# A change to a kernel

A Trainium2 kernel in raw Bass. Each change is traced through the code before it is run; then its result is given, and at the end why.

## The inputs

The reference program's inputs, by name, type and shape:

~~~text
L0_attn_hidden_states: float32 [2, 1024, 256]
L0_attn_Wqkv_w: float32 [4096, 256]
L0_attn_Wqkv_b: float32 [4096]
L0_attn_lambda_q1: float32 [128]
L0_attn_lambda_k1: float32 [128]
L0_attn_lambda_q2: float32 [128]
L0_attn_lambda_k2: float32 [128]
L0_attn_subln_w: float32 [256]
L0_attn_out_w: float32 [256, 2048]
L0_attn_out_b: float32 [256]
L0_ffn_W1: float32 [1024, 256]
L0_ffn_W2: float32 [256, 1024]
L0_ffn_W3: float32 [1024, 256]
L1_attn_Wq: float32 [256, 256]
L1_attn_bq: float32 [256]
L1_attn_Wk: float32 [256, 256]
L1_attn_bk: float32 [256]
L1_attn_Wv: float32 [256, 256]
L1_attn_bv: float32 [256]
L1_attn_Wo: float32 [256, 256]
L1_attn_bo: float32 [256]
L1_ffn_w12: float32 [8, 256, 256]
L1_ffn_w3: float32 [8, 256, 128]
L1_ffn_router_w: float32 [8, 256]
L1_ffn_expert_bias: float32 [8]
L1_ffn_sw1: float32 [1024, 256]
L1_ffn_sw2: float32 [1024, 256]
L1_ffn_sw3: float32 [256, 1024]
~~~

## The kernel

This version passes the check below. Parts that the changes do not touch are left out, as marked.

~~~python
from contextlib import ExitStack
import numpy as np
import concourse.bass as bass
from concourse import mybir
F32 = mybir.dt.float32
F32R = mybir.dt.float32r
BF16 = mybir.dt.bfloat16
ACT = mybir.ActivationFunctionType
ALU = mybir.AluOpType
AX = mybir.AxisListType
P = 128
B, T, HID = 2, 1024, 256
NT = T // P
KC = HID // P
HALF = 512
EPS = 1e-5
D0 = 128
GROUPS0 = 4
HEADS0 = 8
E0 = 2 * D0
LAMBDA_INIT = float(0.8 - 0.6 * np.exp(-0.3 * 1))
SCALE0 = float(D0 ** -0.5)
PROJ0 = 2 * D0 + 2 * 2 * D0 + E0
UNITS0 = 12
SPLIT_STEPS = (8, 9, 10, 11)
# ... lines 26 to 30 left out
K_PAIRS, Q_PAIRS = 4, 3
STACK_LOADS = 8
FIRST_LOADS = 6
PIECES1 = 24
RING1 = 3
PT_COLS = 12 * 512
A_FREE = 1024
GROUPS_V, ROUNDS_V = 5, 2
MAX_ROW = 32
SCALE1 = float(D1 ** -0.5)
CH_F0, CH_SHARED, CH_ROUTED = 8, 8, 8
EXPERTS = 8
CHUNKS = CH_F0 + CH_SHARED + CH_ROUTED
QUAD = 4
FFN_COLS = 2 * KC * P + HID
def build(nc, d):
    with ExitStack() as ctx:
        program(nc, d, ctx)
def program(nc, d, ctx):
    def sem(name):
        return ctx.enter_context(nc.semaphore(name))
    def sb(name, shape, dt=F32, scope=ctx):
        return scope.enter_context(nc.sbuf_tensor(name, shape, dt))
    ps = [ctx.enter_context(nc.psum_tensor(f"ps{i}", [P, 2 * HALF], F32)) for i in range(4)]
    ring = [ps[0][:, 0:HALF], ps[0][:, HALF:], ps[1][:, 0:HALF], ps[1][:, HALF:]]
    xt_bank = [ps[2][:, 0:HALF], ps[2][:, HALF:], ps[3][:, 0:HALF], ps[3][:, HALF:]]
    X = sb("X", [P, NT, HID])
# ... lines 58 to 83 left out
        lam_exp = sb("lam_exp", [P, 2], F32, s)
        hada_raw = sb("hada_raw", [P, P], F32, s)
        hada = sb("hada", [P, P], F32R, s)
        w2a = sb("w2a", [P, CH_F0, HID], F32, s)
        w2b = sb("w2b", [P, CH_F0, HID], F32, s)
        w2_h = sb("w2_h", [P, CH_F0, HID], F32R, s)
        w2_l = sb("w2_l", [P, CH_F0, HID], F32R, s)
    with ExitStack() as s:
        O = sb("O", [P, NT, 4, E0], F32, s)
        ssq = sb("ssq", [P, 2 * STEPS0], F32, s)
        orms = sb("orms", [P, 2, STEPS0], F32, s)
        orstd = sb("orstd", [P, STEPS0], F32, s)
        K_h = sb("K_h", [P, 2, T], F32R, s)
        K_l = sb("K_l", [P, 2, T], F32R, s)
        Q_h = sb("Q_h", [P, 2, 2, T], F32R, s)
        Q_l = sb("Q_l", [P, 2, 2, T], F32R, s)
        V_h = sb("V_h", [P, NT, E0], F32R, s)
        V_l = sb("V_l", [P, NT, E0], F32R, s)
        with ExitStack() as r:
            ones = sb("ones", [HEADS1, T], F32, r)
            zeros = sb("zeros", [2, T], F32, r)
        E1 = [sb(f"E1_{i}", [P, T], F32, s) for i in range(2)]
        E2 = [sb(f"E2_{i}", [P, T], F32, s) for i in range(2)]
        with ExitStack() as r:
            Xn = sb("Xn", [P, NT, HID], F32, r)
        PT_h = [sb(f"PT_h{i}", [P, T], F32R, s) for i in range(2)]
        PT_l = [sb(f"PT_l{i}", [P, T], F32R, s) for i in range(2)]
        nmax = sb("nmax", [P, 4, 2], F32, s)
        lsum = sb("lsum", [P, 4, 2], F32, s)
        rsum = sb("rsum", [P, 8, 2], F32, s)
        mixc = sb("mixc", [P, 4], F32, s)
        sq_junk = sb("sq_junk", [P, E0], F32, s)
        Wo_raw = sb("Wo_raw", [P, 4, HID], F32, s)
        Wo_h = sb("Wo_h", [P, 4, HID], F32R, s)
        Wo_l = sb("Wo_l", [P, 4, HID], F32R, s)
        with ExitStack() as r:
            ramp = sb("ramp", [HEADS1, T], F32, r)
            ramp_hl = sb("ramp_hl", [HEADS1, 2, T], F32R, r)
        On = [sb(f"On{i}", [P, 2, E0], F32, s) for i in range(2)]
        OT_h = [sb(f"OT_h{i}", [P, 4, P], F32R, s) for i in range(2)]
        OT_l = [sb(f"OT_l{i}", [P, 4, P], F32R, s) for i in range(2)]
    s = ctx
    Vs = sb("Vs", [P, NT, HEADS1, 32], F32, s)
    causal = sb("causal", [P, HALF], BF16, s)
    nmax1_cols = sb("nmax1_cols", [P, NT, P], F32R, s)
    Wv_raw = sb("Wv_raw", [P, 2, KC, HID], F32, s)
    Wv_h = sb("Wv_h", [P, 2, KC, HID], F32R, s)
    Wv_l = sb("Wv_l", [P, 2, KC, HID], F32R, s)
    Rw_raw = sb("Rw_raw", [P, KC, P], F32, s)
    Rw_h = sb("Rw_h", [P, KC, P], F32R, s)
    Rw_l = sb("Rw_l", [P, KC, P], F32R, s)
    Fw_raw = [sb(f"Fw_raw{i}", [P, FFN_COLS], F32, s) for i in range(2)]
    with ExitStack() as s:
        Fw_h = [sb(f"Fw_h{i}", [P, FFN_COLS], F32R, s) for i in range(QUAD)]
        Fw_l = [sb(f"Fw_l{i}", [P, FFN_COLS], F32R, s) for i in range(QUAD)]
        silu_g = [sb(f"silu_g{i}", [P, HALF], F32, s) for i in range(2)]
        Hf = [sb(f"Hf{i}", [P, T], F32, s) for i in range(2)]
        H_h = [sb(f"H_h{i}", [P, T], F32R, s) for i in range(2)]
        H_l = [sb(f"H_l{i}", [P, T], F32R, s) for i in range(2)]
        LG = Hf[0]
        sc = sb("sc", [P, NT, EXPERTS], F32, s)
        sel = sb("sel", [P, NT, EXPERTS], F32, s)
        ta = sb("ta", [P, NT, EXPERTS], F32, s)
        tb = sb("tb", [P, NT, EXPERTS], F32, s)
        comb = sb("comb", [P, NT, EXPERTS], F32, s)[:]
        oh = sb("oh", [P, NT, EXPERTS], F32, s)[:]
        tm = sb("tm", [P, NT], F32, s)
    with ExitStack() as s:
        QK_h = sb("QK_h", [P, 4, T], F32R, s)
        QK_l = sb("QK_l", [P, 4, T], F32R, s)
        PT = sb("PT", [P, PT_COLS], F32, s)
        QS = sb("QS", [P, 2 * Q_PAIRS, T], F32R, s)
        KS = sb("KS", [P, K_PAIRS, T], F32R, s)
        nmax1 = sb("nmax1", [P, NT, 2], F32, s)
        nmax1_part = sb("nmax1_part", [P, 2, NT // 2, 2], F32, s)
        rsum1 = sb("rsum1", [P, 4, 4], F32, s)
        with ExitStack() as r:
            Wb_raw = sb("Wb_raw", [P, KC, 4 * P], F32, r)
            Wb_h = sb("Wb_h", [P, KC, 4 * P], F32R, r)
            Wb_l = sb("Wb_l", [P, KC, 4 * P], F32R, r)
        O1 = sb("O1", [P, NT, HID], F32, s)
        masked = sb("masked", [P, RING1, HALF], F32, s)
        OTs = Wv_raw[:].rearrange("p a c n -> p (a c n)")[:, 0:HALF]
        O1T_h, O1T_l = QS[:, 0:KC], QS[:, KC:2 * KC]
    const_in = sem("const_in")
    w2_in = sem("w2_in")
    x_in = sem("x_in")
    out_done = sem("out_done")
    wa_in = sem("wa_in")
    ba_in = sem("ba_in")
    wo_in = sem("wo_in")
    w2_out = sem("w2_out")
    fw_in = [sem("fw_in0"), sem("fw_in1")]
    wb_in = sem("wb_in")
    wv_in = sem("wv_in")
    rw_in = sem("rw_in")
    pre_dve = sem("pre_dve")
    pre_act = sem("pre_act")
    pre_pe = sem("pre_pe")
    pre_hi = sem("pre_hi")
    w2_ready = sem("w2_ready")
    z_done = sem("z_done")
    ln_st = sem("ln_st")
    ln_ag = sem("ln_ag")
    ln_sd = sem("ln_sd")
    ln_rs = sem("ln_rs")
    ln_done = sem("ln_done")
    xt_ps = sem("xt_ps")
    xt_hi = sem("xt_hi")
    xt_lo = sem("xt_lo")
    xb_done = sem("xb_done")
    wa_scaled = sem("wa_scaled")
    ba_scaled = sem("ba_scaled")
    wa_hi = sem("wa_hi")
    wa_lo = sem("wa_lo")
    pj_mm = sem("pj_mm")
    pj_hi = sem("pj_hi")
    pj_dve = sem("pj_dve")
    v_hi = sem("v_hi")
    v_lo = sem("v_lo")
    s_ready = [sem("s_ready0"), sem("s_ready1")]
    nmax_ready = [sem("nmax_ready0"), sem("nmax_ready1")]
    exp_done = [sem("exp_done0"), sem("exp_done1")]
    rsum_ready = sem("rsum_ready")
    mix_ready = sem("mix_ready")
    mix_scaled = sem("mix_scaled")
    p_ready = sem("p_ready")
    pt_ps = sem("pt_ps")
    pt_hi = sem("pt_hi")
    pt_lo = sem("pt_lo")
    pv_done = sem("pv_done")
    o_done = sem("o_done")
    sq_done = sem("sq_done")
    wo_scaled = sem("wo_scaled")
    wo_hi = sem("wo_hi")
    wo_lo = sem("wo_lo")
    or_var = sem("or_var")
    or_act = sem("or_act")
    or_done = sem("or_done")
    on_done = sem("on_done")
    ot_ps = sem("ot_ps")
    ot_hi = sem("ot_hi")
    ot_lo = sem("ot_lo")
    y_mm = sem("y_mm")
    y_added = sem("y_added")
    y_zero = sem("y_zero")
    y_bank = sem("y_bank")
    y_taken = sem("y_taken")
    fw_hi = sem("fw_hi")
    fw_lo = sem("fw_lo")
    gate_mm = sem("gate_mm")
    up_mm = sem("up_mm")
    silu_done = sem("silu_done")
    gu_used = sem("gu_used")
    h_hi = sem("h_hi")
    h_lo = sem("h_lo")
    down_mm = sem("down_mm")
    rw_hi = sem("rw_hi")
    rw_lo = sem("rw_lo")
    lg_mm = sem("lg_mm")
    lg_copy = sem("lg_copy")
    lg_t = sem("lg_t")
# ... lines 246 to 248 left out
    wv_hi = sem("wv_hi")
    wv_lo = sem("wv_lo")
    v1_mm = sem("v1_mm")
    v1_done = sem("v1_done")
    vb_done = sem("vb_done")
    wb_hi = sem("wb_hi")
    wb_lo = sem("wb_lo")
    ramp_in = sem("ramp_in")
    rows_ready = sem("rows_ready")
    rows_out = sem("rows_out")
    u_mm = sem("u_mm")
    u_hi = sem("u_hi")
    u_lo = sem("u_lo")
    ks_in = [sem(f"ks_in{i}") for i in range(K_PAIRS)]
    qs_in = [sem(f"qs_in{i}") for i in range(Q_PAIRS)]
    a_ready = sem("a_ready")
    a_used = sem("a_used")
    nm_both = sem("nm_both")
    nm_hi = sem("nm_hi")
    nm_lo = sem("nm_lo")
    nt_ps = sem("nt_ps")
    n_done = sem("n_done")
    t_ready = sem("t_ready")
    t_used = sem("t_used")
    pv1_done = sem("pv1_done")
    ots_done = sem("ots_done")
    o_ps = sem("o_ps")
    rs1_done = sem("rs1_done")
    k_first = sem("k_first")
    q_first = sem("q_first")
    o1_done = sem("o1_done")
    o1t_ps = sem("o1t_ps")
    o1t_hi = sem("o1t_hi")
    o1t_lo = sem("o1t_lo")
    y1_mm = sem("y1_mm")
    def pass3(pe, out, a_h, a_l, b_h, b_l, start, stop, **kw):
        nc.tensor.matmul(out, a_h, b_h, start=start, stop=False, **kw)
        nc.tensor.matmul(out, a_h, b_l, start=False, stop=False, **kw)
        return nc.tensor.matmul(out, a_l, b_h, start=False, stop=stop, **kw)
    def tile(i, n=P):
        return slice(i * n, (i + 1) * n)
    def key_span(i):
        w = (i + 1) * P
        return [(a, min(w, a + HALF)) for a in range(0, w, HALF)]
    def v_tiles(s):
        return (2 * s, 2 * s + 1) if s < 2 else (s + 2,) if s + 2 < NT else ()
    def out_bank(t, alone):
        return ps[2 if alone and t % 2 else 3][:, HALF:]
    def root_cols(a, half):
        return a.rearrange("p (h t) -> p h t", h=2)[:, :, tile(half, NT // 2)]
    def v_bank(t):
        return ps[3 - t % 2][:, HALF:HALF + E0]
    def tail0(last):
        u = [("u", i) for i in range(UNITS0)]
        if last:
            return [("t", STEPS0 - 2), ("v", STEPS0 - 3), ("t", STEPS0 - 1), ("v", STEPS0 - 2), ("r", 0), ("o", 0),
                    ("v", STEPS0 - 1)]
        return [("t", STEPS0 - 2), *u[0:2], ("v", STEPS0 - 3), *u[2:4], ("t", STEPS0 - 1), ("v", STEPS0 - 2), ("r", 0),
                *u[4:9], ("v", STEPS0 - 1), *u[9:10], ("r", 1), *u[10:]]
    def out0(s, late):
        t = 2 * (s - NT) + 1
        if s == NT - 1:
            return [] if late else [("t", 0)]
        if not NT <= s < NT + NT // 2:
            return []
        return [("t", i) for i in (t + late,) if i < NT] + [("y", t - 1 + late)]
    def bank1(i):
        return ps[i // 2][:, tile(i % 2, HALF)]
    def slot1(p):
        order = """a0 a1 t0 a2 a3 w4 a4 c0 a5 t1 a6 t2 a7 t3 a8 t4 a9 o0 t5 a10 v0 t6 m0 t7 a11 t8 a12
                   t9 a13 t10 a14 n0 a15 t11 t12 t13 a16 a17 v1 a18 t14 a19 t15 a20 t16 a21 t17 t18 a22
                   a23 t19 v2 t20 v3 t21 m1 t22 t23 n1""".split()
        tokens = [(x.rstrip("0123456789"), int(x.lstrip("abcdefghijklmnopqrstuvwxyz"))) for x in order]
        late = (("w", GROUPS_V - 1), ("c", 0), ("o", 0))
        if p == 0:
            return [t for t in tokens if t not in late]
        if p == PAIRS1 - 1:
            return [t for t in tokens if t[0] not in ("a", "m", "n")]
        return list(late) if p == PAIRS1 else tokens
    FIRST1 = [(x.rstrip("0123456789"), int(x.lstrip("abcdefghijklmnopqrstuvwxyzVU"))) for x in
              """U0 U1 V0 V1 V2 V3 U2 U3 U4 U5 U6 U7 a0 a1 V4 a2 a3 V5 a4 a5 V6 a6 a7 V7 m0 a8 a9 a10 a11 n0
                 a12 a13 a14 a15 a16 a17 a18 a19 a20 a21 a22 a23 m1 n1""".split()]
    def unit1_bank(n):
        return bank1(n // 4 * 4 + n % 2)
    def value1_bank(t):
        return bank1(2 + t // 4 * 4 + t % 2)[:, 0:HID]
    def unit1(n):
        return 2 * (n // 4) + n % 2, n // 2 % 2
    def quads(eng, n, body):
        if n > 2:
            with eng.Fori(0, n - 1) as q:
                body(q, False)
        else:
            body(0, False)
        body(n - 1, True)
    def a_piece(j):
        n, k = (j // 4, j % 4) if j < 8 else (j % 2, 4 + (j - 8) // 2)
        i, a = (k, 0) if k < 4 else (4 + (k - 4) // 2, (k - 4) % 2 * HALF)
        return n, i, a, min((i + 1) * P, a + HALF)
    def t_piece(j):
        kb, n, half = (j // 4, j // 2 % 2, j % 2) if j < 16 else (4 + (j - 16) // 2, j % 2, 1)
        return n, kb, half, max(half * HALF, kb * P), (half + 1) * HALF
    T_INDEX = {t_piece(j)[:3]: j for j in range(PIECES1)}
    def v_round(r):
        found = []
        for c in range(4):
            todo = [(kb, n, q) for kb in range(NT) for n, q in ((0, c), (1, 3 - c)) if kb <= 2 * q + 1]
            found.append((c, *todo[r]))
        return found
    def v_group(k):
        return [m for r in range(k * ROUNDS_V, (k + 1) * ROUNDS_V) for m in v_round(r)]
    def v_last(p, j):
        n, kb, half = t_piece(j)[:3]
        return GROUPS_V * p + max(k for k in range(GROUPS_V) for c, b_, n_, q in v_group(k) if (b_, n_, q // 2) == (kb, n, half))
    PT_AT, PT_FREE = {}, {}
    owner, at = {}, 0
    for p in range(PAIRS1):
        for j in range(PIECES1):
            a, z = t_piece(j)[3:]
            at = at if at + z - a <= PT_COLS else 0
            blocks = range(at // P, (at + z - a) // P)
            PT_AT[p, j] = at
            PT_FREE[p, j] = max((v_last(*owner[i]) for i in blocks if i in owner), default=None)
            owner.update((i, (p, j)) for i in blocks)
            at += z - a
    LN_B = 4 * NT
    UNITS_IT = UNITS0 + NT
    R_B = 20
    STORES = 4
    TAKES = NT // 2 * (EXPERTS + 1)
    CONSTS = 8
    FILLS = 9
    block = ctx.enter_context(nc.Block())
    @block.sync
    def _(sp):
        def load_wa(g):
            sp.dma_start(Wa_raw[:], d["wa"][g]).then_inc(wa_in, 16)
        def load_ba(g):
            sp.dma_start(ba[:], d["ba"][g]).then_inc(ba_in, 16)
            sp.dma_start(bva[:], d["bva"][g].partition_broadcast(P)).then_inc(ba_in, 16)
        def load_key_rows(b, p, cols, done):
            half, slot = p // 4, p % K_PAIRS
            for h in (2 * p, 2 * p + 1):
                at, heads = h % 2 * SLOT1, slice(h % 8 * D1, h % 8 * D1 + D1)
                for row, src in ((at, QK_h), (at + D1, QK_h), (at + LOW_K1, QK_l)):
                    sp.dma_start(KS[row:row + D1, slot, cols].bitcast(F32),
                                 src[heads, 2 * half + 1, cols].bitcast(F32)).then_inc(done, 16)
        def load_key_ramps(p, done):
            for h in (2 * p, 2 * p + 1):
                at = h % 2 * SLOT1 + MAX_ROW
                sp.dma_start(KS[at:at + 4, p % K_PAIRS].bitcast(F32), d["krows"][h]).then_inc(done, 16)
        def load_keys(b, p):
            if p == 0:
                sp.wait_ge(filled, FILLS * b + FILLS)
                sp.nop(nofuse=True)
            if p >= K_PAIRS:
                sp.wait_ge(t_ready, PIECES1 * (PAIRS1 * b + p - K_PAIRS + 1))
            load_key_ramps(p, ks_in[p % K_PAIRS] if p else k_first)
            if p == 0:
                load_query_ones(0, q_first)
                for h in range(2):
                    sp.wait_ge(u_lo, 8 * b + 2 * h + 2)
                    load_key_rows(b, p, tile(h, HALF), ks_in[0] if h else k_first)
                    load_query_rows(b, p, tile(h, HALF), qs_in[0] if h else q_first)
                return
            if p == 4:
                sp.wait_ge(u_lo, 8 * b + 8)
            load_key_rows(b, p, slice(0, T), ks_in[p % K_PAIRS])
            load_queries(b, p)
        def load_query_rows(b, p, cols, done):
            half, slot = p // 4, p % Q_PAIRS
            for h in (2 * p, 2 * p + 1):
                at, heads = h % 2 * SLOT1, slice(h % 8 * D1, h % 8 * D1 + D1)
                for row, src in ((at, QK_h), (at + D1, QK_l), (at + LOW_K1, QK_h)):
                    sp.dma_start(QS[row:row + D1, 2 * slot + h % 2, cols].bitcast(F32),
                                   src[heads, 2 * half, cols].bitcast(F32)).then_inc(done, 16)
        def load_query_ones(p, done):
            for h in range(2):
                at = h * SLOT1 + MAX_ROW
                sp.dma_start(QS[at:at + 4, 2 * (p % Q_PAIRS) + h].bitcast(F32), d["qrows"]).then_inc(done, 16)
        def load_first_queries(b, h):
            if h == 0:
                load_query_ones(0, q_first)
            sp.wait_ge(u_lo, 8 * b + 2 * h + 2)
            sp.nop(nofuse=True)
            load_query_rows(b, 0, tile(h, HALF), qs_in[0] if h else q_first)
        def load_queries(b, p):
            if p >= Q_PAIRS:
                sp.wait_ge(t_ready, PIECES1 * (PAIRS1 * b + p - Q_PAIRS + 1))
                sp.nop(nofuse=True)
            load_query_ones(p, qs_in[p % Q_PAIRS])
            if p == 4:
                sp.wait_ge(u_lo, 8 * b + 8)
                sp.nop(nofuse=True)
            load_query_rows(b, p, slice(0, T), qs_in[p % Q_PAIRS])
        def load_chunk(b, c, j, down):
            cc = b * CHUNKS + c
            sp.wait_ge(fw_lo, cc + 1)
            sp.dma_start(Fw_raw[j % 2][:, 0:2 * KC * P], d["fa"][c]).then_inc(fw_in[j % 2], 16)
            sp.dma_start(Fw_raw[j % 2][:, 2 * KC * P:], down).then_inc(fw_in[j % 2], 16)
        def load_x(b):
            sp.dma_start(Xn[:], d["x"][b].rearrange("(t p) n -> p t n", p=P)).then_inc(x_in, 16)
# ... lines 451 to 505 left out
    def _(pe):
# ... lines 507 to 519 left out
        def wait_xt(b, k, h=1):
            pe.wait_ge(xt_lo, LN_B // 2 * b + 4 * k + 2 * h + 2)
# ... lines 522 to 539 left out
        def out_transpose(it, t, alone=False):
            pe.wait_ge(on_done, NT * it + t + 1)
            if t >= (2 if alone else 1):
                pe.wait_ge(ot_lo, NT * it + t - (1 if alone else 0))
            for c in range(4):
                mm = nc.tensor.transpose(out_bank(t, alone)[:, tile(c)], On[t % 2][:, c // 2, tile(c % 2)],
                                         ident[:])
            mm.then_inc(ot_ps, 1)
        def out_product(it, t):
            if t == 0:
                pe.wait_ge(wo_lo, it + 2)
            pe.wait_ge(ot_lo, NT * it + t + 1)
            for c in range(4):
                mm = pass3(pe, ring[t % 2 * 2 + 1][:, 0:HID], OT_h[t % 2][:, c, :], OT_l[t % 2][:, c, :], Wo_h[:, c, :],
                           Wo_l[:, c, :], c == 0, c == 3)
            mm.then_inc(y_mm, 1)
        def attn0_group(b, g, out, last):
            it = b * GROUPS0 + g
            def project_out(s, late):
                for kind, t in out0(s, late) if out else ():
                    if kind == "t":
                        out_transpose(it - 1, t)
                    else:
                        if t >= 2:
                            pe.wait_ge(y_added, 3 * NT * b + NT * (g - 1) + t - 1)
                        out_product(it - 1, t)
            def scores(n):
                h, i = n // NT, n % NT
                if out and n == NT + NT // 2:
                    pe.wait_ge(y_added, 3 * NT * b + NT * g)
                if n == 0:
# ... lines 571 to 580 left out
            def weigh_values(n):
                i = n % NT
                if n < NT:
                    pe.wait_ge(v_lo, NT * it + n + 1)
                pe.wait_ge(pt_lo, STEPS0 * it + n + 1)
                if n >= 1:
                    pe.wait_ge(o_done, STEPS0 * it + n)
                for kb in range(i + 1):
                    mm = pass3(pe, ps[3][:, 0:E0], PT_h[n % 2][:, tile(kb)], PT_l[n % 2][:, tile(kb)], V_h[:, kb, :], V_l[:, kb, :],
                               kb == 0, kb == i)
                mm.then_inc(pv_done, 1)
            def transpose_p(n):
                pe.wait_ge(p_ready, STEPS0 * it + n + 1)
                if n >= 1:
                    pe.wait_ge(pt_lo, STEPS0 * it + n)
                if n == NT // 2:
                    pe.wait_ge(pj_dve, UNITS_IT * it + UNITS_IT)
                for kb in range(n % NT + 1):
                    mm = nc.tensor.transpose(ps[2][:, tile(kb)], E1[n % 2][:, tile(kb)], ident[:])
                mm.then_inc(pt_ps, 1)
# ... lines 601 to 616 left out
            for kind, n in tail0(last):
                if kind == "u":
                    if n % 2 == 0 and n < 4:
                        pe.wait_ge(exp_done[n // 2], STEPS0 * it + STEPS0)
                    project0(it + 1, n)
# ... lines 622 to 627 left out
        def attn0_out(b):
            it = b * GROUPS0 + GROUPS0 - 1
            for t in range(NT):
                if t + 1 < NT:
                    out_transpose(it, t + 1, True)
                if t >= 2:
                    pe.wait_ge(z_done, LN_B * b + t - 1)
                out_product(it, t)
        def gate_up(b, c, j, layer=None):
            cc = b * CHUNKS + c
            pe.wait_ge(fw_lo, cc + 3)
            for h in range(2):
                if layer == 0:
                    transpose_x(b, 1, h)
                    wait_xt(b, 1, h)
                pe.wait_ge(gu_used, 2 * cc + h + 1)
                for k, ready in ((0, gate_mm), (1, up_mm)):
                    for kc in range(KC):
                        w, n = tile(k * KC + kc), tile(h, HALF)
                        mm = pass3(pe, ps[2 + h][:, tile(k, HALF)], Fw_h[j][:, w], Fw_l[j][:, w],
                                   XT_h[:, kc, n], XT_l[:, kc, n], kc == 0, kc == KC - 1)
                    mm.then_inc(ready, 1)
        def down(b, c, j, expert=None):
            cc = b * CHUNKS + c
            w = slice(2 * KC * P, FFN_COLS)
            for t in range(NT):
                if t % 4 == 0:
                    pe.wait_ge(h_lo, 2 * cc + t // 4 + 5)
                if expert is not None and t % 2 == 0:
                    pe.wait_ge(y_taken, TAKES * b + NT // 2 * (expert + 1) + t // 2 + 1)
                mm = pass3(pe, ring[t // 2][:, tile(t % 2, HID)], H_h[j % 2][:, tile(t)], H_l[j % 2][:, tile(t)],
                           Fw_h[j][:, w], Fw_l[j][:, w], expert is not None, True, skip_group_check=True)
                if t in (1, 3, 5):
                    mm.then_inc(y_bank, 1)
            mm.then_inc(down_mm, 1)
        def ffn(b, layer, c0, shared, routed):
            def body(q, last, expert=None):
                for j in range(QUAD):
                    c = q * QUAD + (c0 + j)
                    if not (last and j == QUAD - 1):
                        gate_up(b, c + 1, (j + 1) % QUAD)
                    if j == 0 and expert is None:
                        pe.wait_ge(y_zero, 3 * b + 2 * layer + 1)
                    down(b, c, j, None if expert is None else expert + j)
            gate_up(b, c0, 0, layer)
            if routed:
                with pe.Fori(0, shared // QUAD) as q:
                    body(q, False)
                with pe.Fori(0, routed // QUAD - 1) as q:
                    body(q + shared // QUAD, False, q * QUAD)
                body(shared // QUAD + routed // QUAD - 1, True, routed - QUAD)
            else:
                quads(pe, shared // QUAD, body)
        def values1(b, t):
            if t == 0:
                pe.wait_ge(wv_lo, b + 1)
            if t % 4 >= 2:
                pe.wait_ge(v1_done, NT * b + t - 1)
            for c in range(KC):
                mm = pass3(pe, value1_bank(t), XT_h[:, c, tile(t)], XT_l[:, c, tile(t)], Wv_h[:, 0, c, :],
                           Wv_l[:, 0, c, :], c == 0, c == KC - 1)
            mm.then_inc(v1_mm, 1)
        def project1(b, n):
            if n == 0:
                pe.wait_ge(wb_lo, b + 1)
            if n % 4 >= 2:
                pe.wait_ge(u_lo, 8 * b + n - 1)
            r, h = unit1(n)
            w, x = tile(r // 2 + r % 2 * 2), tile(h, HALF)
            for c in range(KC):
                mm = pass3(pe, unit1_bank(n), Wb_h[:, c, w], Wb_l[:, c, w], XT_h[:, c, x], XT_l[:, c, x], c == 0, c == KC - 1)
            mm.then_inc(u_mm, 1)
        def score_piece(b, p, j):
            n, i, a, z = a_piece(j)
            if p == j == 0:
                for done in (k_first, q_first):
                    pe.wait_ge(done, 16 * STACK_LOADS * (b + 1))
            if j == (0 if p else 8):
                for ring, done in ((K_PAIRS, ks_in), (Q_PAIRS, qs_in)):
                    first = FIRST_LOADS if p % ring == 0 else STACK_LOADS
                    batch = first + STACK_LOADS * (len(range(p % ring, PAIRS1, ring)) - 1)
                    pe.wait_ge(done[p % ring], 16 * (batch * b + first + STACK_LOADS * (p // ring)))
            if p == 0 and j == 2:
                pe.wait_ge(v1_done, NT * b + 3)
            pe.wait_ge(a_used, PIECES1 * (PAIRS1 * b + p) + j + 1 - RING1 + A_FREE)
            mm = nc.tensor.matmul(bank1(j % RING1)[:, 0:z - a], QS[:, 2 * (p % Q_PAIRS) + n, tile(i)],
                                  KS[:, p % K_PAIRS, a:z], start=True, stop=True)
            mm.then_inc(a_ready, 1)
        def max_rows(b, p, half):
            G = PAIRS1 * b + p
            pe.wait_ge(nm_lo, 2 * G + half + 1)
            if half == 0 and p == 0:
                pe.wait_ge(v1_done, NT * b + NT)
            if half == 1:
                pe.wait_ge(n_done, 4 * G + 2)
            elif p >= 2:
                pe.wait_ge(o1_done, G - 1)
            for i in range(4):
                mm = nc.tensor.transpose(bank1(7)[:, tile(i)], nmax1_cols[:, 4 * half + i, :].bitcast(F32), ident[:])
            mm.then_inc(nt_ps, 1)
        def attn1_pair(b, p):
            G = PAIRS1 * b + p
            def score_piece_t(j):
                n, kb, half, a, z = t_piece(j)
                if j in (0, 1, 3):
                    pe.wait_ge(n_done, 4 * G + (1, 3, 3, 4)[j])
                if p == 0 and j < RING1:
                    pe.wait_ge(*((v1_done, NT * b + 4), (u_lo, 8 * b + 7), (u_lo, 8 * b + 8))[j])
                pe.wait_ge(t_used, PIECES1 * G + j + 1)
                bank, base = bank1(RING1 + j % RING1), z - HALF
                mm = nc.tensor.matmul(bank[:, a - base:], KS[:, p % K_PAIRS, tile(kb)], QS[:, 2 * (p % Q_PAIRS) + n, a:z],
                                      start=True, stop=True)
                if a == kb * P:
                    mm = nc.tensor.matmul(bank[:, a - base:a - base + P], mask_r[:], ident_r[:], start=False, stop=True,
                                          skip_group_check=True)
                mm.then_inc(t_ready, 1)
            def weigh_values(p, k):
                G = PAIRS1 * b + p
                last = max(T_INDEX[n, kb, q // 2] for c, kb, n, q in v_group(k))
                pe.wait_ge(t_used, PIECES1 * G + last + 1 + RING1)
                if k == 0:
                    pe.wait_ge(ots_done, G + 1)
                if k == 0 and p == 0:
                    pe.wait_ge(vb_done, NT * b + NT)
                for c, kb, n, q in v_group(k):
                    cut = P if kb == 2 * q + 1 else 0
                    j = T_INDEX[n, kb, q // 2]
                    at = PT_AT[p, j] + q * 2 * P - t_piece(j)[3]
                    mm = nc.tensor.matmul(bank1(6)[32 * c:32 * c + 32, n * 2 * P + cut:(n + 1) * 2 * P],
                                          Vs[:, kb, 2 * p + n, :], PT[:, at + cut:at + 2 * P], start=kb == 0 and n == 0, stop=True,
                                          skip_group_check=True, tile_position=(0, 32 * c))
                mm.then_inc(pv1_done, 1)
            def output(G):
                pe.wait_ge(ots_done, G + 2)
                if p < PAIRS1:
                    pe.wait_ge(n_done, 4 * G + 8)
                else:
                    pe.wait_ge(o1_done, G)
                for blk in range(4):
                    mm = nc.tensor.transpose(bank1(7)[:, tile(blk)], OTs[:, tile(blk)], ident[:])
                mm.then_inc(o_ps, 1)
            for kind, n in slot1(p):
                if kind == "a":
                    score_piece(b, p + 1, n)
                elif kind == "t":
                    score_piece_t(n)
                elif kind == "n":
                    max_rows(b, p + 1, n)
                elif kind == "v":
                    weigh_values(p, n)
                elif kind == "w":
                    weigh_values(p - 1, n)
                elif kind == "o":
                    output(G - 1)
        def attn1_out(b):
            pe.wait_ge(o1_done, PAIRS1 * b + PAIRS1)
            for j in range(NT // 2):
                for c in range(KC):
                    for r in range(2):
                        mm = nc.tensor.transpose(xt_bank[j][:, c * 2 * P + r * P:c * 2 * P + (r + 1) * P],
                                                 O1[:, 2 * j + r, tile(c)], ident[:])
                mm.then_inc(o1t_ps, 1)
            for t in range(NT):
                pe.wait_ge(o1t_lo, 4 * b + t // 2 + 1)
# ... lines 792 to 852 left out
    def _(act):
        def x_parts(b, k, h):
            for j in (2 * h, 2 * h + 1):
                act.wait_ge(xt_ps, LN_B // 2 * b + 4 * k + j + 1)
                nc.scalar.copy(XT_h[:, :, tile(j, 2 * P)], xt_bank[j].rearrange("p (c n) -> p c n", c=KC)).then_inc(xt_hi, 1)
        def ln_sqrt(b, k, h):
            act.wait_ge(ln_ag, LN_B * b + NT * k + 4 * h + 4)
            nc.scalar.activation(sd[:, tile(h, 4)], mv[:, tile(h, 4), 1], ACT.Sqrt, bias=eps_col[:]).then_inc(ln_sd, 1)
        def split_wa(it, i):
            if i == 0:
                act.wait_ge(wa_in, 16 * it + 16)
                q = slice(2 * D0, UNITS0 // 2 * D0)
                nc.scalar.mul(Wa_raw[:, :, q], Wa_raw[:, :, q], SCALE0).then_inc(wa_scaled, 1)
                act.wait_ge(wa_scaled, it + 1)
            part = (slice(None), i // 2, tile(i % 2, PROJ0 // 2))
            nc.scalar.copy(Wa_h[part], Wa_raw[part]).then_inc(wa_hi, 1)
        def scale_ba(it):
            act.wait_ge(ba_in, 32 * it + 32)
            nc.scalar.mul(ba[:, 2:6], ba[:, 2:6], SCALE0).then_inc(ba_scaled, 1)
            act.wait_ge(ba_scaled, it + 1)
        def take0(it, u):
            if u < UNITS0:
                act.wait_ge(pj_mm, UNITS_IT * it + u + 1)
                dst = K_h[:, u // 2, tile(u % 2, HALF)] if u < 4 else \
                    Q_h[:, (u - 4) // 4, (u - 4) // 2 % 2, tile(u % 2, HALF)]
                nc.scalar.activation(dst, ring[u % 4], ACT.Identity, bias=ba[:, u // 2:u // 2 + 1]).then_inc(pj_hi, 1)
        def out_root(it, half):
            act.wait_ge(or_var, 2 * it + half + 1)
            nc.scalar.activation(root_cols(orms[:, 1], half), root_cols(orms[:, 0], half), ACT.Sqrt).then_inc(or_act, 1)
        def out_high(it, t, alone=False):
            if t >= 2:
                act.wait_ge(y_mm, NT * it + t - 1)
            act.wait_ge(ot_ps, NT * it + t + 1)
            nc.scalar.copy(OT_h[t % 2][:], out_bank(t, alone).rearrange("p (c n) -> p c n", c=4)).then_inc(ot_hi, 1)
        def attn0_group(b, g, out, last):
            it = b * GROUPS0 + g
            def project_out(s, late):
                for kind, t in out0(s, late) if out else ():
                    if kind == "t":
                        out_high(it - 1, t)
            def high(n):
                w = (n % NT + 1) * P
                act.wait_ge(pt_ps, STEPS0 * it + n + 1)
                if n >= 2:
                    act.wait_ge(pv_done, STEPS0 * it + n - 1)
                nc.scalar.copy(PT_h[n % 2][:, 0:w], ps[2][:, 0:w]).then_inc(pt_hi, 1)
            def squares(n):
                act.wait_ge(o_done, STEPS0 * it + n + 1)
                act.wait_ge(sq_done, STEPS0 * it + n + 1)
                nc.scalar.activation(sq_junk[:].unsqueeze(1), O[:, n % NT, bass.ds(g % 2 * 2 + n // NT, 1), :], ACT.Square,
                                     accum_out=ssq[:, bass.ds(g % 2 * STEPS0 + n, 1)]).then_inc(sq_done, 1)
            for s in range(STEPS0):
# ... lines 905 to 909 left out
                for m, e in ((0, E1[s % 2]), (1, E2[s % 2])):
                    if m == 1 and s != NT:
                        project_out(s, 0)
                    act.wait_ge(nmax_ready[m], STEPS0 * it + s + 1)
# ... lines 914 to 945 left out
        def attn0_out(b):
            it = b * GROUPS0 + GROUPS0 - 1
            for t in range(1, NT):
                out_high(it, t, True)
                if t == 1:
                    out_root(it, 1)
                if t == NT // 2:
                    ffn_split(b, 0, 0)
        def ffn_split(b, c, j):
            cc = b * CHUNKS + c
            act.wait_ge(fw_in[j % 2], b * (CHUNKS * 16) + (c + (2 - j % 2)) * 16)
            nc.scalar.copy(Fw_h[j][:], Fw_raw[j % 2][:]).then_inc(fw_hi, 1)
        def ffn(b, c0, chunks):
            def body(q, last):
                for j in range(QUAD):
                    c = q * QUAD + (c0 + j)
                    cc = b * CHUNKS + c
                    if not (last and j == QUAD - 1):
                        ffn_split(b, c + 1, (j + 1) % QUAD)
                    act.wait_ge(down_mm, cc + 1)
# ... lines 966 to 972 left out
        def split_wb(it):
            act.wait_ge(wb_in, 16 * it + 16)
            nc.scalar.copy(Wb_h[:], Wb_raw[:]).then_inc(wb_hi, 1)
        def project1(b, n):
            r, h = unit1(n)
            act.wait_ge(u_mm, 8 * b + n + 1)
            nc.scalar.activation(QK_h[:, r, tile(h, HALF)], unit1_bank(n), ACT.Identity, bias=bb[:, r:r + 1]).then_inc(u_hi, 1)
        def max_rows(b, p, half):
            act.wait_ge(nt_ps, 2 * (PAIRS1 * b + p) + half + 1)
            for n in range(2):
                rows = slice(n * SLOT1 + MAX_ROW, n * SLOT1 + MAX_ROW + 2)
                nc.scalar.copy(QS[rows, 2 * (p % Q_PAIRS) + n, tile(half, HALF)], bank1(7)[rows]).then_inc(n_done, 1)
        def attn1_pair(b, p):
            G = PAIRS1 * b + p
            for kind, n in slot1(p):
                if kind == "t":
# ... lines 989 to 992 left out
                    act.wait_ge(t_ready, PIECES1 * G + n + 1)
                    nc.scalar.activation(PT[:, PT_AT[p, n]:PT_AT[p, n] + z - a], bank1(RING1 + n % RING1)[:, at:], ACT.Exp,
                                         scale=SCALE1).then_inc(t_used, 1)
                elif kind == "n":
# ... lines 997 to 1000 left out
        def attn1_out(b):
            for j in range(NT // 2):
                act.wait_ge(o1t_ps, 4 * b + j + 1)
                nc.scalar.copy(O1T_h[:, :, tile(j, 2 * P)],
                               xt_bank[j].rearrange("p (c n) -> p c n", c=KC)).then_inc(o1t_hi, 1)
        def router(b):
            act.wait_ge(lg_t, b + 1)
            nc.scalar.activation(ta[:], ps[1][:].rearrange("p (t n) -> p t n", t=NT)[:, :, 0:EXPERTS], ACT.Exp,
                                 scale=-1.0).then_inc(sig_exp, 1)
# ... lines 1010 to 1020 left out
        with act.Fori(0, B) as b:
# ... lines 1022 to 1038 left out
            for kind, n in FIRST1:
# ... lines 1040 to 1043 left out
                elif kind == "V":
                    act.wait_ge(v1_mm, NT * b + n + 1)
                    nc.scalar.copy(Vs[:, n, :, 0:D1], value1_bank(n).rearrange("p (h e) -> p h e", h=HEADS1)).then_inc(v1_done, 1)
                elif kind == "n":
                    max_rows(b, 0, n)
# ... lines 1049 to 1064 left out
    def _(dve):
        def x_parts(b, k, h):
            for j in (2 * h, 2 * h + 1):
                dve.wait_ge(xt_hi, LN_B // 2 * b + 4 * k + j + 1)
                n = tile(j, 2 * P)
                nc.vector.tensor_tensor(XT_l[:, :, n], xt_bank[j].rearrange("p (c n) -> p c n", c=KC),
                                        XT_h[:, :, n].bitcast(F32), ALU.subtract).then_inc(xt_lo, 1)
        def residual(b, k, t, y):
            return nc.vector.tensor_tensor(X[:, t, :], y, X[:, t, :], ALU.add)
        def stats(b, k, t):
            dve.wait_ge(z_done, LN_B * b + NT * k + t + 1)
            nc.vector.bn_stats(st[:, t, :], X[:, t, :]).then_inc(ln_st, 1)
        def moments(b, k, h):
            dve.wait_ge(ln_st, LN_B * b + NT * k + 4 * h + 4)
            dve.nop(nofuse=True)
            for t in range(4 * h, 4 * h + 4):
                nc.vector.bn_aggr(mv[:, t, :], st[:, t, :]).then_inc(ln_ag, 1)
        def layernorm(b, k, h):
            n = 8 * b + 2 * k + h + 1
            dve.wait_ge(ln_sd, n)
            nc.vector.reciprocal(rstd[:, tile(h, 4)], sd[:, tile(h, 4)]).then_inc(ln_rs, 1)
            dve.wait_ge(ln_rs, n)
            for t in range(4 * h, 4 * h + 4):
                nc.vector.tensor_scalar(X[:, t, :], X[:, t, :], mv[:, t, 0:1], rstd[:, t:t + 1], ALU.subtract,
                                        ALU.mult).then_inc(ln_done, 1)
# ... lines 1090 to 1104 left out
        def take0(it, u):
            h, l = (K_h, K_l) if u < 4 else (Q_h, Q_l)
            at = (slice(None), u // 2) if u < 4 else (slice(None), (u - 4) // 4, (u - 4) // 2 % 2)
            at += (tile(u % 2, HALF),)
            dve.wait_ge(pj_hi, UNITS0 * it + u + 1)
            nc.vector.scalar_tensor_tensor(out=l[at], in0=ring[u % 4], scalar=ba[:, u // 2:u // 2 + 1],
                                           in1=h[at].bitcast(F32), op0=ALU.add,
                                           op1=ALU.subtract).then_inc(pj_dve, 1)
        def out_mean(it, g, half):
            dve.wait_ge(sq_done, STEPS0 * it + (STEPS0 if half else STEPS0 - NT // 2) + 1)
            nc.vector.tensor_scalar(root_cols(orms[:, 0], half), root_cols(ssq[:, bass.ds(g % 2 * STEPS0, STEPS0)], half),
                                    1.0 / E0, EPS, ALU.mult, ALU.add).then_inc(or_var, 1)
        def out_rstd(it, half):
            dve.wait_ge(or_act, 2 * it + half + 1)
            nc.vector.reciprocal(root_cols(orstd[:], half), root_cols(orms[:, 1], half)).then_inc(or_done, 1)
            dve.wait_ge(or_done, 2 * it + half + 1)
        def out_normalise(it, g, t):
            if t >= 2:
                dve.wait_ge(ot_ps, NT * it + t - 1)
            for h in range(2):
                ins = nc.vector.tensor_scalar(On[t % 2][:, h:h + 1, :], O[:, t, bass.ds(g % 2 * 2 + h, 1), :],
                                              orstd[:, h * NT + t:h * NT + t + 1], None, ALU.mult)
            ins.then_inc(on_done, 1)
        def out_low(it, t, alone=False):
            dve.wait_ge(ot_hi, NT * it + t + 1)
            nc.vector.tensor_tensor(OT_l[t % 2][:], out_bank(t, alone).rearrange("p (c n) -> p c n", c=4),
                                    OT_h[t % 2][:].bitcast(F32), ALU.subtract).then_inc(ot_lo, 1)
        def attn0_group(b, g, out, last):
            it = b * GROUPS0 + g
            def project_out(s, late):
                for kind, t in out0(s, late) if out else ():
                    if kind == "t":
                        out_low(it - 1, t)
                        if 1 <= t < NT - 1:
                            out_normalise(it - 1, g + 1, t + 1)
                    else:
                        dve.wait_ge(y_mm, NT * (it - 1) + t + 1)
                        nc.vector.tensor_tensor(X[:, t, :], ring[t % 2 * 2 + 1][:, 0:HID], X[:, t, :],
                                                ALU.add).then_inc(y_added, 1)
            def mix(n):
                dve.wait_ge(exp_done[1], STEPS0 * it + n + 1)
                nc.vector.reciprocal(rsum[:, n % 8, :], lsum[:, n % 4, :]).then_inc(rsum_ready, 1)
                dve.wait_ge(rsum_ready, STEPS0 * it + n + 1)
                nc.vector.scalar_tensor_tensor(out=mixc[:, n % 4:n % 4 + 1], in0=rsum[:, n % 8, 1:2],
                                               scalar=lsum[:, n % 4, 0:1], in1=neglam[:], op0=ALU.mult,
                                               op1=ALU.mult).then_inc(mix_ready, 1)
            def low(n):
                w = (n % NT + 1) * P
                dve.wait_ge(pt_hi, STEPS0 * it + n + 1)
                nc.vector.tensor_tensor(PT_l[n % 2][:, 0:w], ps[2][:, 0:w], PT_h[n % 2][:, 0:w].bitcast(F32),
                                        ALU.subtract).then_inc(pt_lo, 1)
            def output(n):
                dve.wait_ge(pv_done, STEPS0 * it + n + 1)
                nc.vector.tensor_scalar(O[:, n % NT, bass.ds(g % 2 * 2 + n // NT, 1), :],
                                        ps[3][:, 0:E0].unsqueeze(1), rsum[:, n % 8, 0:1], None,
                                        ALU.mult).then_inc(o_done, 1)
            for s in range(STEPS0):
                if s >= 1:
                    mix(s - 1)
                if out and s in (2, 3):
                    if s == 2:
                        dve.wait_ge(xb_done, 2 * b + 1)
# ... lines 1167 to 1198 left out
        def attn0_out(b):
            it, g = b * GROUPS0 + GROUPS0 - 1, GROUPS0 - 1
            def next_tile(t):
                if t + 1 < NT:
                    out_low(it, t + 1, True)
                if t == 0:
                    out_mean(it, g, 1)
                if t == 1:
                    out_rstd(it, 1)
                dve.wait_ge(y_mm, NT * it + t + 1)
            add_norm(b, 0, next_tile, lambda t: residual(b, 0, t, ring[t % 2 * 2 + 1][:, 0:HID]))
        def zero_outputs(layer):
            nc.vector.memset(ps[0][:], 0.0)
            nc.vector.memset(ps[1][:], 0.0).then_inc(y_zero, 2 if layer else 1)
        def gated(b, c, j):
            cc = b * CHUNKS + c
            for h in range(2):
                dve.wait_ge(h_lo, 2 * cc + h + 1)
                dve.wait_ge(silu_done, 2 * cc + h + 1)
                dve.wait_ge(up_mm, 2 * cc + h + 1)
                nc.vector.tensor_tensor(Hf[j % 2][:, tile(h, HALF)], ps[2 + h][:, HALF:], silu_g[h][:],
                                        ALU.mult).then_inc(gu_used, 1)
        def wait_down(b, c, t):
            if t < 6:
                dve.wait_ge(y_bank, 3 * CHUNKS * b + 3 * c + 1 + t // 2)
            else:
                dve.wait_ge(down_mm, b * CHUNKS + c + 3)
        def out_tile(t):
            return ring[t // 2][:, tile(t % 2, HID)]
        def ffn(b, c0, chunks):
            with dve.Fori(0, chunks // QUAD) as q:
                for j in range(QUAD):
                    gated(b, q * QUAD + (c0 + j), j)
        def weigh_expert(b, e, t):
            nc_x = X[:, t, :]
            return nc.vector.scalar_tensor_tensor(out=nc_x, in0=out_tile(t), scalar=comb[:, t, e:e + 1], in1=nc_x,
                                                  op0=ALU.mult, op1=ALU.add)
# ... lines 1236 to 1248 left out
        def routed_out(b, c_last):
            add_norm(b, 3, lambda t: wait_down(b, c_last, t) if t % 2 == 0 else None,
                     lambda t: weigh_expert(b, EXPERTS - 1, t))
        def ffn_out(b, c_last):
            add_norm(b, 1, lambda t: wait_down(b, c_last, t) if t % 2 == 0 else None,
                     lambda t: residual(b, 1, t, out_tile(t)))
        def project1(b, n):
            r, h = unit1(n)
            dve.wait_ge(u_hi, 8 * b + n + 1)
            nc.vector.scalar_tensor_tensor(out=QK_l[:, r, tile(h, HALF)], in0=unit1_bank(n), scalar=bb[:, r:r + 1],
                                           in1=QK_h[:, r, tile(h, HALF)].bitcast(F32), op0=ALU.add,
                                           op1=ALU.subtract).then_inc(u_lo, 1)
        def row_max(G, j):
            n, i, a, z = a_piece(j)
            dst = nmax1[:, i, n:n + 1] if i < 4 else nmax1_part[:, a // HALF, i - 4, n:n + 1]
            dve.wait_ge(a_ready, PIECES1 * G + j + 1)
            scores = bank1(j % RING1)[:, 0:z - a]
            if z == (i + 1) * P:
                dve.nop(nofuse=True)
                nc.vector.tensor_tensor_reduce(out=masked[:, j % RING1, 0:z - a], in0=scores, in1=causal[:, HALF - (z - a):],
                                               scale=-1.0, scalar=3e38, op0=ALU.add, op1=ALU.min,
                                               accum_out=dst).then_inc(a_used, 1)
            else:
                nc.vector.tensor_reduce(dst, scores, AX.X, ALU.max, negate=True).then_inc(a_used, 1)
        def max_cols(G, h):
            tiles = tile(h, 4)
            dve.wait_ge(a_used, PIECES1 * G + (PIECES1 if h else 8) + A_FREE)
            if h == 1:
                nc.vector.tensor_tensor(nmax1[:, tiles], nmax1_part[:, 0], nmax1_part[:, 1], ALU.min).then_inc(nm_both, 1)
                dve.wait_ge(nm_both, G + 1)
            high, low = (nmax1_cols[:, tiles, MAX_ROW + i::SLOT1] for i in range(2))
            nc.vector.tensor_copy(high, nmax1[:, tiles]).then_inc(nm_hi, 1)
            dve.wait_ge(nm_hi, 2 * G + h + 1)
            nc.vector.tensor_tensor(low, nmax1[:, tiles], high.bitcast(F32), ALU.subtract).then_inc(nm_lo, 1)
        def attn1_pair(b, p):
            G = PAIRS1 * b + p
# ... lines 1285 to 1304 left out
        def attn1_out(b):
            for j in range(NT // 2):
                dve.wait_ge(o1t_hi, 4 * b + j + 1)
                n = tile(j, 2 * P)
                nc.vector.tensor_tensor(O1T_l[:, :, n], xt_bank[j].rearrange("p (c n) -> p c n", c=KC),
                                        O1T_h[:, :, n].bitcast(F32), ALU.subtract).then_inc(o1t_lo, 1)
            dve.wait_ge(xb_done, 2 * b + 2)
            add_norm(b, 2, lambda t: dve.wait_ge(y1_mm, NT * b + t // 2 * 2 + 2),
                     lambda t: residual(b, 2, t, out_tile(t)))
# ... lines 1314 to 1319 left out
            def then(ins):
                done[0] += 1
                ins.then_inc(rt_dve, 1)
                dve.wait_ge(rt_dve, R_B * b + done[0])
            def over_e(a):
                return a[:].unsqueeze(2).to_broadcast([P, NT, EXPERTS])
            def over_t(a):
                return a[:].unsqueeze(1).to_broadcast([P, NT, EXPERTS])
            def pick_first_best(vals, tmp, dst):
                then(nc.vector.tensor_reduce(tm[:], vals, AX.X, ALU.max))
                then(nc.vector.tensor_tensor(tmp, vals, over_e(tm), ALU.is_equal))
                then(nc.vector.tensor_tensor(tmp, tmp, over_t(first), ALU.mult))
                then(nc.vector.tensor_reduce(tm[:], tmp, AX.X, ALU.max))
                then(nc.vector.tensor_tensor(dst, tmp, over_e(tm), ALU.is_equal))
# ... lines 1334 to 1417 left out
    def _(pool):
        def low(dst, full, high):
            return nc.gpsimd.tensor_tensor(dst, full, high.bitcast(F32), ALU.subtract)
        def split_wa(it, i):
            pool.wait_ge(wa_hi, 4 * it + i + 1)
            part = (slice(None), i // 2, tile(i % 2, PROJ0 // 2))
            low(Wa_l[part], Wa_raw[part], Wa_h[part]).then_inc(wa_lo, 1)
# ... lines 1425 to 1451 left out
        def ffn_split(b, c, j):
            pool.wait_ge(fw_hi, b * CHUNKS + c + 1)
            low(Fw_l[j][:], Fw_raw[j % 2][:], Fw_h[j][:]).then_inc(fw_lo, 1)
        def out_normalise(b, t):
            it, g = b * GROUPS0 + GROUPS0 - 1, GROUPS0 - 1
            if t % (NT // 2) == 0:
                pool.wait_ge(or_done, 2 * it + t // (NT // 2) + 1)
                pool.nop(nofuse=True)
            if t >= 2:
                pool.wait_ge(ot_ps, NT * it + t - 1)
                pool.nop(nofuse=True)
            for h in range(2):
                ins = nc.gpsimd.tensor_scalar(On[t % 2][:, h, :], O[:, t, g % 2 * 2 + h, :],
                                              orstd[:, h * NT + t:h * NT + t + 1], 1.0, ALU.mult, ALU.mult)
            ins.then_inc(on_done, 1)
        def attn0_out(b):
            for t in range(2, NT):
                out_normalise(b, t)
            ffn_split(b, 0, 0)
        def add_bias(src, row):
            nc.gpsimd.tensor_tensor(X[:], src[:], rows_bc[:, row, :].unsqueeze(1).to_broadcast([P, NT, HID]),
                                    ALU.add).then_inc(xb_done, 1)
        def ffn(b, c0, chunks):
            def body(q, last):
                for j in range(QUAD):
                    c = q * QUAD + (c0 + j)
                    if not (last and j == QUAD - 1):
                        ffn_split(b, c + 1, (j + 1) % QUAD)
                    for h in range(2):
                        n = tile(h, HALF)
                        pool.wait_ge(h_hi, 2 * (b * CHUNKS + c) + h + 1)
                        low(H_l[j % 2][:, n], Hf[j % 2][:, n], H_h[j % 2][:, n]).then_inc(h_lo, 1)
                    if c0 == 0 and c < len(fills):
                        nc.gpsimd.memset(*fills[c]).then_inc(filled, 1)
            fills = [(nmax1_cols[:].bitcast(F32), 0.0), (Vs[:], 1.0)] + \
                [(a[:, tile(i, 2)].bitcast(F32), 0.0) for a, n in ((QS, 3), (KS, 2)) for i in range(n)]
            quads(pool, chunks // QUAD, body)
        def split_wb(it):
            pool.wait_ge(wb_hi, it + 1)
            low(Wb_l[:], Wb_raw[:], Wb_h[:]).then_inc(wb_lo, 1)
# ... lines 1492 to 1495 left out
        pool.sem_inc(a_used, A_FREE)
        pool.sem_inc(t_used, RING1)
        pool.sem_inc(ots_done, 1)
        pool.sem_inc(out_done, 1)
# ... lines 1500 to 1503 left out
        with pool.Fori(0, B) as b:
# ... lines 1505 to 1518 left out
            for n in range(NT):
                pool.wait_ge(v1_done, NT * b + n + 1)
                values = Vs[:, n, :, 0:D1]
                nc.gpsimd.tensor_tensor(values, values, rows_bc[:, 2, :].rearrange("p (h e) -> p h e", h=HEADS1),
# ... lines 1523 to 1530 left out
def kernel(**inputs):
# ... lines 1532 to 1535 left out
    def rows(w):
        return w.T.reshape(-1, P, w.shape[0]).transpose(1, 0, 2)
# ... lines 1538 to 1551 left out
    def chunks(gate, up):
        return [np.concatenate([rows(g).reshape(P, -1), rows(u).reshape(P, -1)], axis=1)
                for g, u in zip(gate.reshape(-1, P, HID), up.reshape(-1, P, HID))]
# ... lines 1555 to 1581 left out
    d = {k[3:]: nc.dram_tensor(k, v.shape, F32, kind="ExternalInput").ap() for k, v in arrays.items()}
    d["out"] = nc.dram_tensor("out", (B, T, HID), F32, kind="ExternalOutput").ap()
    d["w2s"] = nc.dram_tensor("w2s", (CH_F0, P, HID), F32, kind="Internal").ap()
    d["krows"] = nc.dram_tensor("krows", (HEADS1, 4, T), F32, kind="Internal").ap()
    d["qrows"] = nc.dram_tensor("qrows", (4, T), F32, kind="Internal").ap()
# ... lines 1587 to 1590 left out
~~~

## The check

Each version is built for the chip and then run in the instruction-level simulator with its race detector on. The run must end, and the outputs must be finite and agree with the reference within bounds. A version can fail by a data race, a semaphore race, a deadlock, NaN or inf, wrong values, a read of memory that it has not written, or a refusal by the build. The simulator fills memory that was never written with NaN and refuses most reads of bytes that still belong to an earlier tile.

## Change 1, to the kernel above

~~~diff
--- before.py
+++ after.py
@@ -326,7 +326,7 @@
             return [t for t in tokens if t[0] not in ("a", "m", "n")]
         return list(late) if p == PAIRS1 else tokens
     FIRST1 = [(x.rstrip("0123456789"), int(x.lstrip("abcdefghijklmnopqrstuvwxyzVU"))) for x in
-              """U0 U1 V0 V1 V2 V3 U2 U3 U4 U5 U6 U7 a0 a1 V4 a2 a3 V5 a4 a5 V6 a6 a7 V7 m0 a8 a9 a10 a11 n0
+              """U0 U1 V0 V1 V2 V3 U2 U3 U4 U5 a0 a1 a2 a3 U6 a4 a5 U7 a6 a7 m0 V4 V5 a8 a9 V6 V7 a10 a11 n0
                  a12 a13 a14 a15 a16 a17 a18 a19 a20 a21 a22 a23 m1 n1""".split()]
     def unit1_bank(n):
         return bank1(n // 4 * 4 + n % 2)
~~~

### Trace

1. The diff has one hunk, in the string FIRST1. U6 and U7 move from before a0 to after a3 and after a5. V4 to V7 move behind m0: V4 and V5 before a8, V6 and V7 before a10. The same tokens remain, and no wait, count or buffer changes. Touched by position: the PSUM banks of `unit1_bank`, `value1_bank` and `bank1(j % RING1)`, and the semaphores u_mm, u_hi, u_lo, v1_mm, v1_done, a_ready, a_used.

2. Banks by hand. `bank1(n // 4 * 4 + n % 2)` gives U0:0, U1:1, U2:0, U3:1, U4:4, U5:5, U6:4, U7:5. `bank1(2 + t // 4 * 4 + t % 2)` gives V0:2, V1:3, V2:2, V3:3, V4:6, V5:7, V6:6, V7:7. Pieces a0, a1, a2, a3 go to banks 0, 1, 2, 0. m0 is DVE's `max_cols`; n0 transposes into bank 7.

3. Do U6 and U7 still find banks 4 and 5 free? `if n % 4 >= 2: pe.wait_ge(u_lo, 8 * b + n - 1)` asks for 8b+5 before U6 and 8b+6 before U7. DVE increments u_lo in unit order, so U4 and U5 have been read by then. The wait moves with the unit, which settles both.

4. Do V4 to V7 and n0 keep their order? V6 waits for v1_done 8b+5 and V7 for 8b+6, so V4 and V5 have been copied out. n0 has `pe.wait_ge(v1_done, NT * b + NT)`, and V7 precedes n0 on PE, so bank 7 is free and the wait is satisfiable. m0 needs `PIECES1 * G + 8 + A_FREE`, which a0 to a7 supply, and it stands after a7.

5. Can the new order lock up? a0 needs k_first and q_first at 128(b+1): two ramp (or ones) DMAs plus six row DMAs each, which SP issues after u_lo 8b+2. U0 and U1 are ahead of a0, so that arrives. a8 needs the second-half rows, issued after u_lo 8b+4, and U2 and U3 are also ahead. Pair 4 needs u_lo 8b+8, which comes much later. No cycle appears in the printed lines.

6. Which waits did U6 and U7 give a0 and a1 in the earlier order? PE passed u_lo ≥ 8b+5 and then ≥ 8b+6 before reaching a0. DVE posts u_lo for U2 as its third and for U3 as its fourth, and each follows `dve.wait_ge(u_hi, 8 * b + n + 1)`. Those two waits therefore proved that ACT and DVE had finished with U2 in bank 0 and U3 in bank 1.

7. What proves it now? PE's last steps before a0 are U2 (u_lo ≥ 8b+1), U3 (u_lo ≥ 8b+2), U4 and U5 (no wait, 4 % 4 = 0 and 5 % 4 = 1), then a0. a0 waits k_first and q_first, whose DMAs require only u_lo 8b+2, meaning U0 and U1. `pe.wait_ge(a_used, ... + j + 1 - RING1 + A_FREE)` for b=0, j=0 asks A_FREE-2, met by `pool.sem_inc(a_used, A_FREE)`. For b=1 it asks 192-2+A_FREE, satisfied by the previous batch's pieces. None of these speaks of U2.

8. Could v1_done carry the order? PE's V2 and V3 waits come before U2 is issued. a2's wait for v1_done 8b+3 concerns V2, which is ahead of U2 in ACT's order, and it comes after a0 and a1 anyway. So nothing orders a0's `start=True` write of `bank1(0)[:, 0:128]` after ACT's `QK_h` activation and DVE's `QK_l` subtraction from U2. The same holds for a1 (n=0, i=1, 256 columns) against U3 in bank 1, since a1 adds only an a_used wait. Row DMAs after u_lo 8b+2 take time, which may hide the overlap, but elapsed time is not a dependency.

9. The Trainium skill's PSUM page says that two engines on one bank and quadrant at once collide, and that PSUM is to be semaphore-guarded by bank × quadrant. Here the same bytes are also overwritten before a proven read. PE's FIRST1 dispatch loop is among the omitted lines; no printed wait there covers U2.

10. Later pieces: a3 waits for a_used of a0, and DVE issues that row_max after the U2 to U5 work, so bank 0 is ordered from there. t0, t1 and t2 keep their v1_done 8b+4, u_lo 8b+7 and u_lo 8b+8 waits for banks 3, 4 and 5.

11. Weighing: the counts and lock-up questions close. The missing edges for a0 against U2 and a1 against U3 remain on every schedule, in both batches. The forecast is a data race on PSUM bank 0, reported before any wrong value.

Verdict before the run: it fails with a data race (chance of passing: 8 in 100).

### Result

The version failed with a data race.

~~~text
PsumBankConflict: PSUM bank conflict (core 0): PE WRITE(ps0) and the earlier Activation READ(ps0) both use PSUM bank 0, partitions 0-31, and nothing orders them: the earlier instruction is Activation instruction #480 and engine PE is only synchronized with Activation instructions through #479.
Prior Instruction I-9437 : ACT Activation wait:S[u_mm]>=R[Activation_tmp_9420] out=[dt.float32r@QK_h_set+512:[[4096, 128], [1, 512]]] in=[dt.float32@ps0_set:[[1024, 128], [1, 512]], dt.float32@bb_set:[[4, 128], [1, 1]], 1, 0] func=ActivationFunctionType.Identity  update:S[u_hi]++1
Current Instruction I-4272 :  PE Matmult wait:S[a_used]>=R[PE_tmp_4269] out=[dt.float32@ps0_set:[[1024, 128], [1, 128]]] in=[dt.float32r@KS_set:[[4096, 128], [1, 128]], dt.float32r@QS_set:[[6144, 128], [1, 128]]] start_tensor_calc=True stop_tensor_calc=True tile_size=(128, 128) tile_position=(0, 0)  update:S[a_ready]++1
~~~

## Trying a fix

Steps 7 and 8 found this: I-9437 is ACT's U2 read of `ps0`, #480 beyond #479, and I-4272 is a0. a0 and a1 need `u_lo` 8b+3 and 8b+4. Separately, `masked` slots 0 and 1 overlay `Wb_l`, which moved U6 and U7 still read; `Wb_raw` should lie there.

~~~diff
--- before.py
+++ after.py
@@ -159,7 +159,7 @@
         rsum1 = sb("rsum1", [P, 4, 4], F32, s)
         with ExitStack() as r:
-            Wb_raw = sb("Wb_raw", [P, KC, 4 * P], F32, r)
             Wb_h = sb("Wb_h", [P, KC, 4 * P], F32R, r)
             Wb_l = sb("Wb_l", [P, KC, 4 * P], F32R, r)
+            Wb_raw = sb("Wb_raw", [P, KC, 4 * P], F32, r)
         O1 = sb("O1", [P, NT, HID], F32, s)
         masked = sb("masked", [P, RING1, HALF], F32, s)
@@ -708,4 +708,6 @@
                     batch = first + STACK_LOADS * (len(range(p % ring, PAIRS1, ring)) - 1)
                     pe.wait_ge(done[p % ring], 16 * (batch * b + first + STACK_LOADS * (p // ring)))
+            if p == 0 and j < 2:
+                pe.wait_ge(u_lo, 8 * b + j + 3)
             if p == 0 and j == 2:
                 pe.wait_ge(v1_done, NT * b + 3)
~~~

Each `u_lo` wait follows DVE's subtraction, itself after ACT's copy, so banks 0 and 1 are free; U2 and U3 precede both waits, so no cycle forms. `O1` takes 8 KiB and now covers `Wb_h` and `Wb_l`, while `masked` starts on spent `Wb_raw`, at no extra space. The risk is the left-out load of `Wb_raw`, whose new bytes likely overlay layer-0 buffers that the same final product frees. Passing is likely. Chance of passing: 83 in 100.

The patched version passed the check.

The run confirms that the patched version ends with right values and no reported conflict; it was not run on a chip. The patch cures the race and keeps the new order. It gives up only a0's and a1's overlap with the emptying of U2 and U3. The `Wb_raw` hunk was not run alone, so the overlay fault rests on the printed allocations, and its forecast guessed at the left-out load.

## Why change 1 failed

The deciding rule is stated by the message and by the Trainium skill's PSUM page: two engines on one bank and quadrant must be ordered. Before the change, the waits on `u_lo` ahead of U6 and U7 protected a0 and a1, because both units came first on PE. By that page the hardware does not arbitrate, so a chip is exposed to a collision error or wrong data; DMA delay may hide it (not run).

The code shows a second fault of the same reorder, which no run reported. A buffer that reuses the bytes of a closed scope may be written only after the last read of the data that the earlier buffer still holds there. The three `Wb` tensors take 12 KiB, `O1` takes the first 8 KiB of the same space, and `masked` begins where `Wb_l` did. Before the change all units preceded a0 on PE, so `a_ready` kept `row_max` behind their reads. With U6 and U7 behind a3, `row_max` of a1 could write columns 0 to 255 of the second `Wb_l` row while U6 had yet to read its columns 128 to 255.

The trace in hindsight. The forecast was right about the race. Step 6 decided it by naming the waits that left with U6 and U7, and step 7 recounted what remained before a0. The 192 of step 7 rests on PAIRS1 = 8, whose line is left out, though the slot arithmetic suggests it. PE's FIRST1 loop was also left out (step 9); the message settles that no wait in it covers U2. The passing run settles the doubt of step 5: the new order does not lock up, also with the two added waits. The race of a1 with U3, named in step 8, has no run of its own; the patched version closes it. The list in step 1 of what the move touches omits the SBUF bytes that `masked` shares with `Wb_l`, so the trace did not weigh that overlay.

To carry over. When a reorder moves a PE step behind another, list which earlier PSUM reads its waits also proved finished for the steps it used to precede, and check that each new writer of those banks is still ordered after those reads, by a wait of its own or by a chain of other waits. Then do the same for the SBUF operands of the moved step: a later step that it used to precede may write a buffer laid over them.
